# A change to a kernel

A Trainium2 kernel in raw Bass. Each change is traced through the code before it is run; then its result is given, and at the end why.

## The inputs

The reference program's inputs, by name, type and shape:

~~~text
L0_attn_x: float32 [4, 512, 256]
L0_attn_wq_codes: float32 [256, 2048]
L0_attn_wq_scales: float32 [8, 2048]
L0_attn_bq: float32 [2048]
L0_attn_wk_codes: float32 [256, 2048]
L0_attn_wk_scales: float32 [8, 2048]
L0_attn_bk: float32 [2048]
L0_attn_wv_codes: float32 [256, 2048]
L0_attn_wv_scales: float32 [8, 2048]
L0_attn_bv: float32 [2048]
L0_attn_wo_codes: float32 [2048, 256]
L0_attn_wo_scales: float32 [64, 256]
L0_attn_bo: float32 [256]
L0_ffn_router_w: float32 [64, 256]
L0_ffn_router_bias: float32 [64]
L0_ffn_gate_w: float32 [64, 64, 256]
L0_ffn_up_w: float32 [64, 64, 256]
L0_ffn_down_w: float32 [64, 256, 64]
L0_ffn_sh_gate_w: float32 [2, 256, 256]
L0_ffn_sh_up_w: float32 [2, 256, 256]
L0_ffn_sh_down_w: float32 [2, 256, 256]
~~~

## The kernel

This version passes the check below. Parts that the changes do not touch are left out, as marked.

~~~python
from contextlib import ExitStack
import numpy as np
import concourse.bass as bass
from concourse import mybir
F32 = mybir.dt.float32
F32R = mybir.dt.float32r
I32 = mybir.dt.int32
BF16 = mybir.dt.bfloat16
F16 = mybir.dt.float16
ACT = mybir.ActivationFunctionType
ALU = mybir.AluOpType
X = mybir.AxisListType.X
P = 128
D = 256
DC = D // P
# ... lines 16 to 19 left out
F = 64
CAP = 32
# ... lines 22 to 26 left out
EG = 4
NG = E // EG
# ... lines 29 to 66 left out
    def at(self, offset, name, shape, dt=F32):
        size = int(np.prod(shape[1:])) * (2 if dt in (BF16, F16) else 4)
        assert offset + size <= self.end, (name, offset, size, self.end)
        return self.nc.alloc_sbuf_tensor_at(name, shape, dt, offset=self.base + offset)
# ... lines 71 to 83 left out
def macaron_layer(nc, a, out):
    rows = nc.dram_tensor("rows", (N, ROW), F32).ap()
    zrows = [nc.dram_tensor(f"zrows{n}", (K * N + NG * P, D), F32).ap() for n in range(2)]
    with ExitStack() as ctx:
# ... lines 88 to 90 left out
        for k in range(2):
            xT.append(m.keep(f"xT{k}", [P, DC, N], F32R))
            xh.append(nc.alloc_sbuf_tensor_at(f"xh{k}", [P, DC, 2 * N], F16, offset=nc.sbuf_base - 4 * DC * N))
        ident, twice = m.keep("ident", [P, P]), m.keep("twice", [P, P])
        down_t = m.keep("down_t", [P, N // 2])
        rank_w = m.keep("rank_w", [P, P], BF16)
        selj = m.keep("selj", [E, EG, NG])
# ... lines 98 to 105 left out
        rw = m.keep("rw", [P, DC, 2 * E], F32R)
        pick = m.keep("pick", [P, E])
        gw = [m.keep(f"gw{k}", [P, DC, SH], F32R) for k in range(2)]
        uw = [m.keep(f"uw{k}", [P, DC, SH], F32R) for k in range(2)]
# ... lines 110 to 119 left out
        first = m.keep("first", [P, CAP])
        cand = m.keep("cand", [E, 2 * CAP])
        top = m.keep("top", [E, CAP])
# ... lines 123 to 140 left out
        A, Bm, C0, Dm, Em, Fm, SIZE = 0, 16384, 47104, 71680, 97344, 113728, 121920
# ... lines 142 to 154 left out
        z = [m.at(Bm + 4096 * s, f"z{s}", [P, 4 * D]) for s in range(ZS)]
        z_place = [Bm + 4096 * s for s in range(7)] + [Em + 4096 * s for s in range(3)] + [Fm, Fm + 4096] \
            + [A + 4096 * s for s in range(4)]
        zl = [m.at(o, f"zl{i}", [P, 4 * D]) for i, o in enumerate(z_place)]
        oT = [[m.at(Bm + 16384 + 4096 * s + 2048 * k, f"oT{k}_{s}", [P, S], F16) for k in range(2)] for s in range(2)]
        axn = m.at(Bm + 24576, "axn", [P, 4, D])
        sil = [m.at(C0 + 2048 * k, f"sil{k}", [P, CH]) for k in range(2)]
        hid = [m.at(C0 + 4096 + 2048 * k, f"hid{k}", [P, CH]) for k in range(2)]
        hT = [m.at(C0 + 8192 + 8192 * k, f"hT{k}", [P, SM, CH], F32R) for k in range(2)]
        h = [m.at(C0 + 2048 * s, f"h{s}", [P, 2, S], F16) for s in range(4)]
        pT = [m.at(C0 + 8192 + 8192 * s, f"pT{s}", [P, 2 * 4, S], F16) for s in range(2)]
        pr = [m.at(Em + 2048 * s, f"pr{s}", [P, S]) for s in range(4)]
        v = [[m.at(Em + 8192 + 4096 * s + 2048 * k, f"v{k}_{s}", [P, 4, 2 * HD], F16) for k in range(2)] for s in range(2)]
        keys = m.at(Dm + 4096, "keys", [P, N // 2])
        maskT = m.at(Dm + 10240, "maskT", [P, N // 2], BF16)
        shares = [m.at(Dm + 512 * t, f"shares{t}", [P, P]) for t in range(4)]
# ... lines 171 to 178 stand in the diff
        qT = [[m.at(Dm + 4096 * s + 2048 * k, f"qT{k}_{s}", [P, S], F16) for k in range(2)] for s in range(2)]
        kT = [[m.at(Dm + 8192 + 4096 * s + 2048 * k, f"kT{k}_{s}", [P, S], F16) for k in range(2)] for s in range(2)]
        vs = [m.at(Dm + 16384 + 2048 * s, f"vs{s}", [P, 2, 2 * HD]) for s in range(2)]
        junk = [m.at(Dm + 20480 + 1024 * s, f"junk{s}", [P, S], BF16) for s in range(2)]
        xn = [m.at((Fm, Fm + 4096, Em, Em + 4096)[s], f"xn{s}", [P, 4, D]) for s in range(4)]
        raw_cs = m.at(Fm, "raw_cs", [P, 2, 4, D])
        raw_g = m.at(C0 + 8192, "raw_g", [P, DC, SH])
        raw_u = m.at(C0 + 12288, "raw_u", [P, DC, SH])
        raw_d = m.at(C0 + 16384, "raw_d", [P, SM, D])
        raw_r = m.at(Dm + 8192, "raw_r", [P, DC, E])
        rank_f = m.at(Dm, "rank_f", [P, P])
        gate0, gate1, up0, up1, tb0, tb1, rl0, rl1 = m.banks(("gate0", "gate1", "up0", "up1", "tb0", "tb1", "rl0", "rl1"))
# ... lines 191 to 202 stand in the diff
        q = dict(zip(names.split(), sems))
        def several(name, count):
            group = [nc.alloc_semaphore(name=f"{name}{s}") for s in range(count)]
            sems.extend(group)
            return group
        x_in, rows_out, raw_in, xg_in = several("x_in", 4), several("rows_out", 4), several("raw_in", RAWS[0]), several("xg_in", XGS)
        z_out, z_in, zl_in, zeroed, bv_in = several("z_out", YS), several("z_in", ZS), several("zl_in", NT), several("zeroed", 2), several("bv_in", 2)
        p_turned = [several(f"p_turned{s}_", 4) for s in range(2)]
        @ctx.callback
        def _():
            nc.clear_and_free_semaphores(sems)
            nc.all_engine_barrier()
        block = ctx.enter_context(nc.Block())
        CONSTS, PACE, QK_AT = 12, 5, 9
        shared = ((raw_r, [rw[:, :, k * E:(k + 1) * E] for k in range(2)], "in_r"), (raw_g, [t[:] for t in gw], "in_g"),
                  (raw_u, [t[:] for t in uw], "in_u"), (raw_d, [t[:] for t in dw], "in_d"))
# ... lines 219 to 237 left out
        def gate_up_of(G, k, e):
            part = raw_at(G)[:, k * 2 * EG * F:(k + 1) * 2 * EG * F]
            return part.rearrange("p (w e f) -> p w e f", w=2, e=EG)[:, :, e, :]
        def down_of(G, e):
            return raw_at(G)[e % 2 * F:(e % 2 + 1) * F, 4 * D + e // 2 * D:4 * D + (e // 2 + 1) * D]
# ... lines 243 to 247 left out
        def _(pe):
# ... lines 249 to 262 left out
            def warm_y(lap, n):
                pe.wait_ge(q["y_sb"], NG * (lap + 1))
                keep_warm(rl1, n)
            def turn(C):
# ... lines 267 to 269 left out
                elif C == 4:
                    pe.wait_ge(q["y_sb"], NG)
# ... lines 272 to 281 left out
                for h in range(2):
                    if 0 < C < 4:
                        pe.wait_ge(q["lo_done"], 2 * (C - 1) + h + 1)
                    for t in range(2):
                        for d in range(DC):
                            ins = pe.transpose(turn_bank(C)[h][:, d * 2 * P + t * P:d * 2 * P + (t + 1) * P],
                                               xn_of(C)[:, 2 * h + t, d * P:(d + 1) * P], ident[:])
                    ins.then_inc(q["xt_turned"], 1)
            def router(C):
# ... lines 291 to 296 left out
                for d in range(DC):
                    for k, u in enumerate(xT):
                        ins = pe.matmul(rl[c % 2][:], rw[:, d, :], u[:, d, (C % NCH) * CH:(C % NCH + 1) * CH],
                                        start=(d == 0 and k == 0), stop=(d == DC - 1 and k == 1))
                ins.then_inc(q["lgT_done"], 1)
            def logits(C):
                c = chunk_of(C)
                pe.wait_ge(q["lgT_sb"], c + 1)
                pe.wait_ge(q["pick_ready"], 1)
                for t in range(4):
                    ins = pe.matmul(rl[c % 2][:, t * E:(t + 1) * E], lgT[:, t * P:(t + 1) * P], pick[:], start=True, stop=True)
                ins.then_inc(q["lg_done"], 1)
            def gate_up(n):
                lap, ch, mi = n // 16, n // SM % NCH, n % SM
                if n == 0:
                    pe.wait_ge(q["p_lo"], 3)
                elif n == 16:
                    pe.wait_ge(q["exp_done"], 4 * U)
                elif n == 17:
                    pe.wait_ge(q["v_sum"], U)
                if n % SM == 0:
# ... lines 318 to 324 stand in the diff
                    for d in range(DC):
                        ins = mm3(pe, bank[bank_of(n)][:], [u[:, d, mi * P:(mi + 1) * P] for u in wt],
                                  [u[:, d, ch * CH:(ch + 1) * CH] for u in xT], d == 0, d == DC - 1)
                ins.then_inc(q["gu_done"], 1)
            def expert_sums(c):
                pe.wait_ge(q["sum_ready"], 3)
                for t in range(4):
                    pe.wait_ge(zl_in[4 * (c - NCH) + t], 32)
                    for k in range(K):
                        pe.matmul(tb[t // 2][:, (t % 2) * D:(t % 2 + 1) * D], shares[t][:], zl[4 * (c - NCH) + t][:, k * D:(k + 1) * D],
                                  start=False, stop=False)
            def down(c):
                lap, final = c // NCH, c == 2 * NCH - 1
                if not final:
                    pe.wait_ge(q["hlo_done"], SM * (c + 1))
                if c == 0:
# ... lines 341 to 357 left out
            def turn_mask(lap):
                pe.wait_ge(q["mask_ready"], NCH * (lap + 1))
                pe.wait_ge(q["sh_done"], NCH * (lap + 1))
                for i in range(NT // 2):
                    ins = pe.transpose(rl[i // 4][:, (i % 4) * P:(i % 4 + 1) * P],
                                       mask[:, 2 * i:2 * i + 2, :].rearrange("p a e -> p (a e)"), ident[:])
# ... lines 364 to 371 left out
            def candidates(lap):
                pe.wait_ge(q["first_done"], lap + 1)
                for b in range(2):
                    ins = pe.matmul(rl0[0:E, b * CAP:(b + 1) * CAP], ident[:, b * E:(b + 1) * E], first[:],
                                    start=True, stop=True)
                ins.then_inc(q["cand_done"], 1)
            def table(lap):
                pe.wait_ge(q["top_done"], lap + 1)
                for j in range(EG):
                    ins = pe.matmul(rl1[j * CAP:(j + 1) * CAP, 0:NG], top[:], selj[:, j, :], start=True, stop=True)
                ins.then_inc(q["tab_done"], 1)
            def turn_expert(G):
                pe.wait_ge(xg_in[G % XGS], 16 * (G // XGS + 1))
                if G % NG == 0:
                    pe.wait_ge(q["hid_ready"], 16 * (G // NG) + AMID[0])
                pe.wait_ge(q["sb_x"], G)
                for k in range(DC):
                    ins = pe.transpose(b_x[:, k * P:(k + 1) * P], xg[G % XGS][:, k * P:(k + 1) * P], ident[:])
                ins.then_inc(q["turned"], 1)
            def expert_in(G):
                s = G % 2
                pe.wait_ge(*raw_landed(G))
# ... lines 394 to 420 stand in the diff
                b0, h = 2 * batch_of(u) * S, u % 2
                for d in range(DC):
                    ins = mm3(pe, bank[:], [t[:, 2 * n + d, h * HD:(h + 1) * HD] for t in w[pair_of(u) % 2]],
                              [t[:, d, b0:b0 + S] for t in xh], d == 0, d == DC - 1)
                return ins
            def queries(u):
                if u % (2 * B) == 0:
                    pe.wait_ge(q["aw_ready"], 4 * pair_of(u) + 1)
                if u < 2 * B:
                    pe.wait_ge(q["lo_done"], 2 * (4 + batch_of(u)) + 2)
                if u > 0:
                    pe.wait_ge(q["q_lo"], u)
                project(b_p0, 0, u).then_inc(q["q_done"], 1)
            def keys_of(u):
                if u % (2 * B) == 0:
                    pe.wait_ge(q["aw_ready"], 4 * pair_of(u) + 2)
# ... lines 437 to 441 left out
            def norm_qk(p):
                pe.wait_ge(q["qk_squared"], p + 1)
                if p == 0:
                    pe.wait_ge(q["ehid_done"], QK_AT)
# ... lines 446 to 451 left out
            def norm(p):
                pe.wait_ge(q["squared"], p + 1)
                if p == 0:
                    pe.wait_ge(q["ehid_done"], NG)
# ... lines 456 to 460 left out
            def values(n):
# ... lines 462 to 473 left out
                for t in range(2):
                    t0 = 2 * batch_of(n) * S + (2 * (n % 2) + t) * P
                    for d in range(DC):
                        ins = mm3(pe, b_v[:, t * D:(t + 1) * D], [u[:, d, t0:t0 + P] for u in xh],
                                  [u[:, 4 + d, :] for u in w[pair_of(n) % 2]], d == 0, d == DC - 1)
# ... lines 479 to 538 left out
            gate_up(2)
            logits(3)
            gate_up(3)
            turn_mask(0)
            rank(0)
            gate_up(4)
            gate_up(5)
            down(0)
            candidates(0)
            gate_up(6)
            table(0)
            gate_up(7)
            gate_up(8)
            turn_expert(0)
            turn_expert(1)
            expert_in(0)
# ... lines 555 to 621 stand in the diff
            gate_up(12)
            norm(0)
            warm_down(2, 6)
            gate_up(13)
            down(2)
            warm_y(0, 8)
            gate_up(14)
            turn(4)
            gate_up(15)
            keys_of(0)
            queries(0)
            values(0)
            queries(1)
            keys_of(1)
            scores(0, 0)
            scores(0, 1)
# ... lines 638 to 875 left out
            gate_up(20)
            turn(11)
            warm_out(9)
            router(11)
            logits(11)
            gate_up(21)
            turn_mask(1)
            rank(1)
            gate_up(22)
            down(4)
            gate_up(23)
            candidates(1)
            keep_warm(rl1, 9)
            table(1)
            gate_up(24)
            warm_down(5, 4)
# ... lines 892 to 961 stand in the diff
            down(6)
            gate_up(29)
            warm_y(1, 5)
            gate_up(30)
            gate_up(31)
            down(7)
        @block.scalar
        def _(act):
            def job(j):
                src, (hi, lo), sem = shared[j]
                act.wait_ge(q[sem], 16)
                act.activation(hi, src[:], ACT.Copy).then_inc(q["p_hi"], 1)
            def zero_out(piece):
                n = K * N // ZPIECES[0]
                act.wait_ge(q["chain"], 1)
                act.dma_start(zrows[0][piece * n:(piece + 1) * n, :].rearrange("(p a r) d -> p a (r d)", p=P, r=4),
                              zero[:].unsqueeze(1).broadcast_to([P, n // P // 4, 4 * D])).then_inc(zeroed[0], 16)
# ... lines 979 to 990 left out
            def high(C):
                for h in range(2):
                    qd = 2 * (C % 4) + h
                    act.wait_ge(q["xt_turned"], 2 * C + h + 1)
                    if 4 <= C < 8:
                        act.activation(halves_of(C, h)[0], turn_bank(C)[h][:].rearrange("p (c t) -> p c t", c=DC), ACT.Copy,
                                       scale=2.0).then_inc(q["hi_done"], 1)
                        continue
                    act.activation(xT[0][:, :, qd * 2 * P:(qd + 1) * 2 * P],
                                   turn_bank(C)[h][:].rearrange("p (c t) -> p c t", c=DC), ACT.Copy).then_inc(q["hi_done"], 1)
            def silu(n):
# ... lines 1002 to 1006 left out
                act.activation(sil[n % 2][:], gate[bank_of(n)][:], ACT.Silu).then_inc(q["sil_done"], 1)
            def hidden_high(n):
# ... lines 1009 to 1013 left out
                act.activation(hT[0][:, n % SM, :], hid[n % 2][:], ACT.Copy).then_inc(q["hhi_done"], 1)
            def logits_out(C):
# ... lines 1016 to 1020 left out
                    act.wait_ge(q["lg_done"], c)
                act.activation(lgT[:], rl[c % 2][:], ACT.Copy).then_inc(q["lgT_sb"], 1)
            def exp_weights(lap):
                act.wait_ge(q["sh_done"], NCH * (lap + 1))
                act.activation(ex[:], ex[:], ACT.Exp).then_inc(q["exp_done_w"], 1)
            def mask_out(lap):
                for b in range(2):
                    act.wait_ge(q["maskT_done"], 2 * lap + b + 1)
                    act.activation(maskT[:, b * 512:(b + 1) * 512], rl[b][:], ACT.Copy).then_inc(q["maskT_sb"], 1)
            def gathered(G):
                s = G % 2
                act.wait_ge(q["turned"], G + 1)
                if G >= 2:
                    act.wait_ge(q["act_done"], G - 1)
                act.activation(xgT[s][:], b_x.rearrange("p (k t) -> p k t", k=DC), ACT.Copy).then_inc(q["sb_x"], 1)
            def expert_silu(G):
# ... lines 1037 to 1048 stand in the diff
                if G >= YS:
                    act.wait_ge(z_out[G % YS], 16 * (G // YS))
                act.activation(y[G % YS][:], b_y, ACT.Copy, scale=ws[:, G % NG:G % NG + 1]).then_inc(q["y_sb"], 1)
            def queries(u):
                act.wait_ge(q["q_done"], u + 1)
                act.wait_ge(q["qk_ready"], pair_of(u) + 1)
                if u >= 2:
                    act.wait_ge(q["s_done"], 4 * (u - 1))
                act.activation(qT[u % 2][0][:], b_p0[:], ACT.Identity, bias=bqs[:, pair_of(u) % 2, u % 2:u % 2 + 1]
                               ).then_inc(q["q_hi"], 1)
            def keys_of(u):
                act.wait_ge(q["k_done"], u + 1)
                act.wait_ge(q["qk_ready"], pair_of(u) + 1)
                if u >= 2:
                    act.wait_ge(q["s_done"], 4 * (u - 1))
                act.activation(kT[u % 2][0][:], b_p1[:], ACT.Identity, bias=bks[:, pair_of(u) % 2, u % 2:u % 2 + 1]
                               ).then_inc(q["k_hi"], 1)
            def values(n):
                g, half = n // 2, n % 2
# ... lines 1068 to 1070 left out
                act.activation(v[g % 2][0][:, 2 * half:2 * half + 2, :].rearrange("p t f -> p (t f)"),
                               vs[half][:].rearrange("p t f -> p (t f)"), ACT.Copy).then_inc(q["v_hi"], 1)
# ... lines 1073 to 1082 left out
            def probs_high(u, i):
# ... lines 1084 to 1089 left out
                act.activation(h[n % 4][:, 0, :], pr[n % 4][:], ACT.Copy).then_inc(q["p_high"], 1)
            def outputs(u):
# ... lines 1092 to 1094 left out
                act.activation(oT[u % 2][0][:], b_o[:], ACT.Copy, scale=2.0 ** -OBITS).then_inc(q["o_hi"], 1)
# ... lines 1096 to 1146 left out
            silu(3)
            mask_out(0)
            hidden_high(2)
            hidden_high(3)
            zero_out(2)
            zero_out(3)
            exp_weights(0)
            silu(4)
            silu(5)
            hidden_high(4)
            hidden_high(5)
            silu(6)
            silu(7)
            gathered(0)
            gathered(1)
            expert_silu(0)
# ... lines 1163 to 1169 stand in the diff
            gathered(4)
            expert_out(0)
# ... lines 1172 to 1200 stand in the diff
            gathered(11)
            expert_silu(10)
# ... lines 1203 to 1233 stand in the diff
            squares(0)
            silu(12)
            hidden_high(11)
            silu(13)
            normalise(4)
            hidden_high(12)
            hidden_high(13)
            high(4)
            silu(14)
            squares_qk(1)
            silu(15)
            hidden_high(14)
            hidden_high(15)
            keys_of(0)
            queries(0)
            queries(1)
# ... lines 1250 to 1476 left out
            normalise(11)
            hidden_high(18)
            high(11)
            silu(19)
            silu(20)
            logits_out(11)
            exp_weights(1)
            mask_out(1)
            silu(21)
            hidden_high(19)
            hidden_high(20)
            silu(22)
            silu(23)
            hidden_high(21)
            hidden_high(22)
            hidden_high(23)
# ... lines 1493 to 1519 stand in the diff
            gathered(24)
# ... lines 1521 to 1564 stand in the diff
            silu(28)
            silu(29)
            hidden_high(28)
            hidden_high(29)
            silu(30)
            silu(31)
            hidden_high(30)
            hidden_high(31)
        @block.vector
        def _(dve):
            own = Chain(dve, q["chain"])
            def low_job(j):
                src, (hi, lo), sem = shared[j]
                dve.wait_ge(q["p_hi"], j + 1)
                dve.tensor_tensor(lo, src[:], f32(hi), ALU.subtract).then_inc(q["p_lo"], 1)
            def statistics(C):
# ... lines 1581 to 1583 left out
                elif C < 8:
                    dve.wait_ge(q["x_added"], 2 * (C - 4) + 2)
                    if C < 6:
                        dve.wait_ge(q["x_done"], 4 * (C - 4) + 4)
                    else:
                        dve.wait_ge(q["xp_done"], 4 * (C - 6) + 4)
# ... lines 1590 to 1599 left out
            def shift(C):
# ... lines 1601 to 1604 left out
                dve.scalar_tensor_tensor(out=nmr[:, t], in0=mv[:, t, 0], scalar=-1.0, in1=rstd[:, t], op0=ALU.mult,
                                         op1=ALU.mult).then_inc(q["nmr_ready"], 1)
            def low(C):
                for h in range(2):
                    qd = 2 * (C % 4) + h
                    dve.wait_ge(q["hi_done"], 2 * C + h + 1)
                    if 4 <= C < 8:
                        hi, lo = halves_of(C, h)
                        dve.scalar_tensor_tensor(out=lo, in0=turn_bank(C)[h][:].rearrange("p (c t) -> p c t", c=DC), scalar=2.0,
                                                 in1=hi, op0=ALU.mult, op1=ALU.subtract).then_inc(q["lo_done"], 1)
                        continue
                    hi, lo = (t[:, :, qd * 2 * P:(qd + 1) * 2 * P] for t in xT)
                    dve.tensor_tensor(lo, turn_bank(C)[h][:].rearrange("p (c t) -> p c t", c=DC), f32(hi), ALU.subtract
                                      ).then_inc(q["lo_done"], 1)
            def picks():
                dve.wait_ge(q["consts"], 2)
                dve.tensor_tensor(pick[:], ident[:, 0:E], ident[:, E:2 * E], ALU.add).then_inc(q["pick_ready"], 1)
# ... lines 1622 to 1626 left out
            def route(C):
# ... lines 1628 to 1633 left out
                own.did(dve.tensor_tensor(lgb[s][:, :, 0:E], lg, rbias[:].unsqueeze(1).broadcast_to([P, 4, E]), ALU.add))
                own.did(dve.tensor_reduce(mx[:, t], lg, X, ALU.max))
                own.wait()
                dve.tensor_tensor(ex[:, t, :], lg, mx[:, t].unsqueeze(2).broadcast_to([P, 4, E]), ALU.subtract
# ... lines 1638 to 1648 left out
            def hidden(n):
# ... lines 1650 to 1654 left out
                dve.tensor_tensor(hid[n % 2][:], up[bank_of(n)][:], sil[n % 2][:], ALU.mult).then_inc(q["hid_ready"], 1)
# ... lines 1656 to 1662 left out
            def range_weights(j):
                dve.wait_ge(q["qk_ready"], 1)
                codes = raw_of(j)[0]
                dve.tensor_scalar(codes, codes, qk_scale[:, j:j + 1].bitcast(F32), 1.0, ALU.mult, ALU.mult
# ... lines 1667 to 1675 left out
            def add_shared(c):
                if c == 2 * NCH - 1:
                    dve.wait_ge(q["x_done"], NT + 4)
                for o in range(2):
# ... lines 1680 to 1682 left out
                    dve.scalar_tensor_tensor(out=xs, in0=tb[o][:], scalar=0.5, in1=xs, op0=ALU.mult, op1=ALU.add
                                             ).then_inc(q["x_added"], 1)
            def sum_weights(lap):
                dve.wait_ge(q["w_ready"], lap + 1)
                if lap > 0:
                    dve.wait_ge(q["xp_done"], 8)
# ... lines 1689 to 1691 left out
            def spread_shares():
                dve.wait_ge(q["consts"], CONSTS + 3)
                dve.wait_ge(q["sum_ready"], 2)
                dve.wait_ge(q["turned"], 2 * NG)
                for t in range(4):
                    ins = dve.tensor_scalar(shares[t][:], twice[:], share[:, NT - 4 + t:NT - 3 + t], None, ALU.mult)
# ... lines 1698 to 1705 left out
            def first_keys(n):
                best8 = first[:, 8 * n:8 * n + 8]
                ins = dve.max(best8, keys[:])
                if n == CAP // 8 - 1:
# ... lines 1710 to 1715 left out
            def top_keys(lap):
                dve.wait_ge(q["cand_done"], lap + 1)
                own.did(dve.tensor_copy(cand[:], rl0[0:E, 0:2 * CAP]))
                own.wait()
                for n in range(CAP // 8):
                    best8 = top[:, 8 * n:8 * n + 8]
                    ins = dve.max(best8, cand[:])
                    if n == CAP // 8 - 1:
# ... lines 1724 to 1729 left out
            def indices(lap):
                dve.wait_ge(q["tab_done"], lap + 1)
                own.did(dve.tensor_scalar(slot_f[:], rl1[:, 0:NG], -1.0, RANK + 4.0 * N + 3.0, ALU.mult, ALU.add))
                own.wait()
                own.did(dve.tensor_tensor(slot_i[:], slot_f[:], dump[:], ALU.min))
                own.did(dve.tensor_scalar(slot_t[:], slot_f[:], float(K * N - 1), None, ALU.min))
                own.wait()
                dve.tensor_single_scalar(tok_i[:], slot_t[:], 2, ALU.arith_shift_right).then_inc(q["idx_ready"], 1)
            def slot_weights(G):
                s, g = G % 2, G % NG
                dve.wait_ge(xg_in[G % XGS], 16 * (G // XGS + 1))
                if G >= 2:
                    dve.wait_ge(q["ws_ready"], G - 1)
                own.did(dve.tensor_tensor(wtmp[s][:], xg[G % XGS][:, D:ROW], sel[:, 60 - EG * g:60 - EG * g + E], ALU.mult))
                own.wait()
                dve.tensor_reduce(ws[:, g:g + 1], wtmp[s][:], X, ALU.add).then_inc(q["ws_ready"], 1)
# ... lines 1746 to 1755 stand in the diff
                if lap == 0:
                    dve.wait_ge(z_in[I % ZS], 16 * (I // ZS + 1))
                else:
                    dve.wait_ge(zl_in[i], 32)
                own.did(dve.tensor_tensor(zi[:, 0:2 * D], zi[:, 0:2 * D], zi[:, 2 * D:4 * D], ALU.add))
                own.wait()
                own.did(dve.tensor_tensor(zi[:, 0:D], zi[:, 0:D], zi[:, D:2 * D], ALU.add))
                own.wait()
                dve.wait_ge(q["x_added"], 2 * (NCH * lap + i // 4 + 1))
                dve.wait_ge(q["sum_ready"], lap + 1)
                dve.scalar_tensor_tensor(out=x[:, i, :], in0=zi[:, 0:D], scalar=share[:, i:i + 1], in1=x[:, i, :], op0=ALU.mult,
                                         op1=ALU.add).then_inc(q["x_done"], 1)
            def queries(u):
                dve.wait_ge(q["q_hi"], u + 1)
                dve.wait_ge(q["qk_ready"], pair_of(u) + 1)
                dve.scalar_tensor_tensor(out=qT[u % 2][1][:], in0=b_p0[:], scalar=bqs[:, pair_of(u) % 2, u % 2:u % 2 + 1],
# ... lines 1772 to 1777 left out
            def scales_qk(p):
# ... lines 1779 to 1784 left out
                own.did(dve.tensor_scalar(qk_scale[:], qk_halves[:], -float(2 ** ZBITS), 203.0 * 2 ** ZBITS, ALU.mult, ALU.add))
                own.did(dve.tensor_scalar(qk_undo[:], qk_halves[:], float(2 ** ZBITS), 50.0 * 2 ** ZBITS, ALU.mult, ALU.add))
                own.wait()
                own.did(dve.scalar_tensor_tensor(out=kappa[:, s:s + 1], in0=qk_undo[:, 0:1].bitcast(F32), scalar=SCALE,
                                                 in1=qk_undo[:, 1:2].bitcast(F32), op0=ALU.mult, op1=ALU.mult))
                for scaled, b, k in ((bqs, bq, 0), (bks, bk, 1)):
                    own.did(dve.scalar_tensor_tensor(out=scaled[:, s, :], in0=b[:, 2 * p:2 * p + 2], scalar=2.0,
                                                     in1=qk_scale[:, k:k + 1].bitcast(F32).broadcast_to([P, 2]),
                                                     op0=ALU.mult, op1=ALU.mult))
                own.wait()
                dve.tensor_scalar(minus_kappa[:, s:s + 1], kappa[:, s:s + 1], -1.0, None, ALU.mult).then_inc(q["qk_ready"], 1)
            def scales(p):
# ... lines 1797 to 1802 left out
                own.did(dve.tensor_scalar(vo_scale[:, s, :], halves[:], -float(2 ** ZBITS), 202.0 * 2 ** ZBITS, ALU.mult, ALU.add))
                own.did(dve.tensor_scalar(vo_undo[:, s, :], halves[:], float(2 ** ZBITS), 51.0 * 2 ** ZBITS, ALU.mult, ALU.add))
                own.wait()
                own.did(dve.scalar_tensor_tensor(out=o_undo[:, s:s + 1], in0=vo_undo[:, s, 0:1].bitcast(F32), scalar=2.0 ** (OBITS + 1),
                                                 in1=vo_undo[:, s, 1:2].bitcast(F32), op0=ALU.mult, op1=ALU.mult))
                dve.tensor_scalar(bvb[s][:], bvb[s][:], vo_scale[:, s, 0:1].bitcast(F32), 2.0, ALU.mult, ALU.mult
                                  ).then_inc(q["scale_ready"], 1)
            def values(n):
# ... lines 1811 to 1815 left out
                dve.tensor_tensor(vs[n % 2][:], b_v[:].rearrange("p (t f) -> p t f", t=2),
                                  bvb[s][:].unsqueeze(1).broadcast_to([P, 2, 2 * HD]), ALU.add).then_inc(q["v_sum"], 1)
            def maxima(u, i):
# ... lines 1819 to 1826 left out
                dve.tensor_scalar(nmax[:, u % 2, i:i + 1], peaks[:, n % 2:n % 2 + 1], minus_kappa[:, s:s + 1],
                                  PBITS * float(np.log(2.0)), ALU.mult, ALU.add).then_inc(q["nmax_ready"], 1)
            def sums(u):
# ... lines 1830 to 1837 left out
                dve.tensor_tensor(rinv[:, u % 4, :], rsum_o[:], o_undo[:, s:s + 1].broadcast_to([P, 4]), ALU.mult).then_inc(q["rinv_ready"], 1)
            def outputs(u):
                dve.wait_ge(q["o_hi"], u + 1)
                dve.scalar_tensor_tensor(out=oT[u % 2][1][:], in0=b_o[:], scalar=2.0 ** -OBITS, in1=oT[u % 2][0][:],
                                         op0=ALU.mult, op1=ALU.subtract).then_inc(q["o_lo"], 1)
            def add(u, o):
# ... lines 1844 to 1848 left out
                for t in range(2):
                    i = 2 * o + t
                    xs = x[:, batch_of(u) * 4 + i, :]
                    ins = dve.scalar_tensor_tensor(out=xs, in0=b_out[:, t * D:(t + 1) * D],
                                                   scalar=rinv[:, u % 4, i:i + 1], in1=xs, op0=ALU.mult, op1=ALU.add)
                ins.then_inc(q["ax_added"], 1)
            def fills():
# ... lines 1856 to 1860 left out
                for e in range(EG):
                    own.did(dve.memset(sel[e * CAP:(e + 1) * CAP, 60 + e:61 + e], 0.5))
# ... lines 1863 to 2265 left out
        def _(pool):
# ... lines 2267 to 2288 left out
            def masked(lap):
                pool.wait_ge(q["exp_done_w"], lap + 1)
                pool.wait_ge(q["mask_ready"], NCH * (lap + 1))
                pool.tensor_tensor(ex[:], ex[:], mask[:], ALU.mult).then_inc(q["w_ready"], 1)
            def gather(G):
# ... lines 2294 to 2299 left out
                if g >= PACE:
                    pool.wait_ge(q["turned"], G - PACE + 1)
                if G >= XGS:
                    if g < PACE:
                        pool.wait_ge(q["turned"], G - XGS + 1)
                    pool.wait_ge(q["ws_ready"], G - XGS + 1)
# ... lines 2306 to 2308 left out
            def scatter(G):
# ... lines 2310 to 2312 left out
                pool.wait_ge(q["y_sb"], G + 1)
                pool.indirect_dma_start(out=zrows[lap], out_offset=bass.IndirectOffsetOnAxis(ap=slot_i[:, g:g + 1], axis=0),
                                        in_=y[G % YS][:], in_offset=None).then_inc(z_out[G % YS], 16)
            def combine(I):
                zi = z[I % ZS]
                pool.wait_ge(z_in[I % ZS], 16 * (I // ZS + 1))
                pool.tensor_tensor(zi[:, 0:2 * D], zi[:, 0:2 * D], zi[:, 2 * D:4 * D], ALU.add).then_inc(q["zp_chain"], 1)
                pool.wait_ge(q["zp_chain"], 3 * (I - 8) + 1)
                pool.tensor_tensor(zi[:, 0:D], zi[:, 0:D], zi[:, D:2 * D], ALU.add).then_inc(q["zp_chain"], 1)
                pool.wait_ge(q["zp_chain"], 3 * (I - 8) + 2)
                pool.wait_ge(q["x_added"], 2 * (I // 4 + 1))
                pool.wait_ge(q["sum_ready"], 1)
                pool.tensor_scalar(zi[:, 0:D], zi[:, 0:D], share[:, I:I + 1], 1.0, ALU.mult, ALU.mult).then_inc(q["zp_chain"], 1)
                pool.wait_ge(q["zp_chain"], 3 * (I - 8) + 3)
                pool.tensor_tensor(x[:, I, :], x[:, I, :], zi[:, 0:D], ALU.add).then_inc(q["xp_done"], 1)
            def scale_weights(p, j):
                codes, scales = raw_of(j)
                pool.wait_ge(q["aw_in"], 16 * (2 * p + j // 2 + 1))
                pool.tensor_tensor(codes, codes, scales, ALU.mult).then_inc(q["w_mul"], 1)
            def range_weights(p, j):
# ... lines 2333 to 2339 left out
                pool.tensor_scalar(codes, codes, scale, 1.0, ALU.mult, ALU.mult).then_inc(q["w_scaled"], 1)
# ... lines 2341 to 2344 left out
            def high_weights(p, j):
# ... lines 2346 to 2349 left out
                elif p == 1:
                    pool.wait_ge(q["x_done"], 8)
                    pool.wait_ge(q["xp_done"], 8)
# ... lines 2353 to 2359 left out
            def add_bias(b):
                pool.wait_ge(q["in_bo"], 16)
                pool.wait_ge(q["ax_added"], 2 * (2 * B * BIASED + 2 * b + 2))
                pool.tensor_tensor(x[:, 4 * b:4 * b + 4, :], x[:, 4 * b:4 * b + 4, :], bo[:].unsqueeze(1).broadcast_to([P, 4, D]),
# ... lines 2364 to 2368 left out
            def values(n):
                g, half = n // 2, n % 2
                pool.wait_ge(q["v_hi"], n + 1)
                hi, lo = (t[:, 2 * half:2 * half + 2, :].rearrange("p t f -> p (t f)") for t in v[g % 2])
                pool.tensor_tensor(lo, vs[half][:].rearrange("p t f -> p (t f)"), hi, ALU.subtract).then_inc(q["v_lo"], 1)
# ... lines 2374 to 2396 left out
            def identity():
                then(pool.memset(ident[:], 0.0))
                then(pool.affine_select(out=ident[:], in_=ident[:], compare_op=ALU.not_equal, fill=1.0,
# ... lines 2400 to 2411 left out
            def selectors():
                then(pool.iota(dump[:], [[P, NG]], base=K * N, channel_multiplier=1, allow_small_or_imprecise_dtypes=True))
                then(pool.memset(selj[:], 0.0))
                then(pool.affine_select(out=selj[:], in_=selj[:], compare_op=ALU.not_equal, fill=1.0, base=0,
                                        pattern=[[-1, EG], [-EG, NG]], channel_multiplier=1))
# ... lines 2417 to 2660 left out
        def _(sp):
            def load(G):
                if G == NG:
                    sp.wait_ge(q["out_done"], 2 * U)
                if G % NG >= RAWS[G // NG]:
                    sp.wait_ge(q["y_done"], G - RAWS[G // NG] + 1)
# ... lines 2667 to 2705 left out
            def load_z(I):
                lap, i = I // NT, I % NT
                if i == 0:
                    sp.wait_ge(q["y_done"], NG * (lap + 1))
                    for s in range(YS):
                        sp.wait_ge(z_out[s], 16 * len(range(s, NG * (lap + 1), YS)))
                if ZS <= I < 8 + ZS:
                    sp.wait_ge(q["x_done"], I - ZS + 1)
                elif 8 + ZS <= I < NT:
                    sp.wait_ge(q["xp_done"], I - ZS - 7)
# ... lines 2716 to 2753 left out
            def store_x(i):
                if i < 12:
                    sp.wait_ge(q["x_done"], 8 + i + 1)
# ... lines 2757 to 2759 left out
                sp.dma_start(out.rearrange("b (i p) d -> (b i) p d", p=P)[i, :, :], x[:, i, :]).then_inc(q["stored"], 16)
# ... lines 2761 to 2944 left out
            sp.wait_ge(q["stored"], 16 * NT)
NAMES = ("x wq_codes wq_scales wk_codes wk_scales wv_codes wv_scales wo_codes wo_scales bq bk bv bo".split(),
         "router_w router_bias gate_w up_w down_w sh_gate_w sh_up_w sh_down_w".split())
def laid_out(t):
    def lines(w):
        return w.reshape(-1, P, w.shape[-1]).transpose(1, 0, 2)
    def pairs(which):
        cols = [lines(t[w + which]).reshape(P, DC, PAIRS, 2 * HD).transpose(2, 0, 1, 3) for w in ("wq", "wk", "wv")]
        rows = t["wo" + which].reshape(PAIRS, 2, P, D).transpose(0, 2, 1, 3)
        return np.stack([np.concatenate([cols[0], cols[1]], 2), np.concatenate([cols[2], rows], 2)], 1)
    def grouped(w):
        return w.transpose(0, 2, 1).reshape(NG, EG, DC, P, F).transpose(0, 3, 2, 1, 4)
# ... lines 2957 to 2959 left out
    down = t["down_w"].reshape(NG, EG // 2, 2, D, F).transpose(0, 2, 4, 1, 3).reshape(NG, P, EG * P)
# ... lines 2961 to 2984 left out
~~~

## The check

Each version is built for the chip and then run in the instruction-level simulator with its race detector on. The run must end, and the outputs must be finite and agree with the reference within bounds. A version can fail by a data race, a semaphore race, a deadlock, NaN or inf, wrong values, a read of memory that it has not written, or a refusal by the build. The simulator fills memory that was never written with NaN and refuses most reads of bytes that still belong to an earlier tile. The race detector takes semaphore waits and drains, with what follows from them, as order. Queue order serves between TensorE's matmuls and transposes, except in the row-tile case below; on another engine it does not order a compute instruction's write after an earlier compute instruction's read, whatever the distance. It also counts as data races, when nothing orders them, two engines on one PSUM bank and 32-partition quadrant, reads included; two matmuls from different row tiles of one tiling mode into one bank and quadrant; and two Pool instructions in which different Q7 cores both read or both write the same 16 partitions, the cores being counted from each operand's start partition. A wait on an engine's compute instruction covers its earlier compute instructions. Most reads of SBUF or PSUM bytes last written under another tensor's name are refused, padding included.

## Change 1, to the kernel above

~~~diff
--- before.py
+++ after.py
@@ -171,8 +171,7 @@
         xg = [m.at(Dm + 12288 + 1280 * s if s < 4 else Dm + 1280 * (s - 4), f"xg{s}", [P, ROW]) for s in range(XGS)]
         xgT = [m.at(Dm + 17408 + 1024 * s, f"xgT{s}", [P, DC, P]) for s in range(2)]
         esil = [m.at(Dm + 19456 + 256 * s, f"esil{s}", [P, F]) for s in range(2)]
-        ehid = [m.at(Dm + 19968 + 512 * s, f"ehid{s}", [P, 2, F]) for s in range(2)]
-        ehT = [m.at(Dm + 20992 + 512 * s, f"ehT{s}", [P, P]) for s in range(2)]
+        ehT = [m.at(Dm + 19968 + 256 * s, f"ehT{s}", [P, F]) for s in range(4)]
         wtmp = [m.at(Dm + 22016 + 256 * s, f"wtmp{s}", [P, E]) for s in range(2)]
         ws = m.at(Dm + 22528, "ws", [P, NG])
         y = [m.at(Dm + 22592 + 1024 * s if s < 3 else Dm + 8192 + 1024 * (s - 3), f"y{s}", [P, D]) for s in range(YS)]
@@ -191,12 +190,12 @@
         b_s0, b_s1, b_s2, b_v, b_o, b_out, b_p0, b_p1 = m.banks(("b_s0", "b_s1", "b_s2", "b_v", "b_o", "b_out", "b_p0",
                                                                  "b_p1"))
         gate, up, tb, rl, b_s, b_p = ((gate0, gate1), (up0, up1), (tb0, tb1), (rl0, rl1), (b_s0, b_s1, b_s2), (b_p0, b_p1))
-        b_x, b_h, b_act, b_y = gate1[:, 0:D], up1[:, 0:P], rl0[:, 0:P], rl1[:, 0:D]
+        b_x, b_act, b_y = gate1[:, 0:D], (rl0[:, 0:P], up1[:, 0:P]), rl1[:, 0:D]
         ctx.enter_context(nc.psum_tensor("all_banks", [P, 8 * 512], F32))
         names = ("consts p_hi p_lo veps_ready rstd_ready nmr_ready xn_ready xt_turned hi_done lo_done "
                  "lgT_done lgT_sb pick_ready lg_done sh_done exp_done_w sum_ready w_ready w_out mask_ready maskT_done maskT_sb kidx_done keys_done "
                  "first_done cand_done top_done tab_done idx_ready gu_done sil_done hid_ready hhi_done hlo_done down_done x_added "
-                 "turned sb_x act_done esil_done ehid_done h_turned sb_h y_done y_sb ws_ready x_done xp_done zp_chain stored "
+                 "turned sb_x act_done esil_done ehid_done y_done y_sb ws_ready x_done xp_done zp_chain stored "
                  "chain aw_in w_mul w_hi aw_ready bo_added s_done nmax_ready exp_done rinv_ready p_split p_high pv_done q_done "
                  "q_hi q_lo k_done k_hi k_lo v_done v_sum v_hi v_lo o_hi o_lo out_done ax_added qk_squared qk_normed qk_ready w_scaled peak_ready squared normed scale_ready in_r in_g in_u in_d in_b in_rb in_bo")
         sems = [nc.alloc_semaphore(name=n) for n in names.split()]
@@ -318,7 +317,7 @@
                     pe.wait_ge(q["lo_done"], 2 * (ch + 8 * lap) + 2)
                 if n % 16 == AMID[-1] + 1:
                     pe.wait_ge(q["sb_x"], NG * (lap + 1))
-                    pe.wait_ge(q["sb_h"], NG * (lap + 1))
+                    pe.wait_ge(q["ehid_done"], NG * (lap + 1))
                 if n >= 2:
                     pe.wait_ge(q["hid_ready"], piece_ahead(n) + 1)
                 for bank, wt in ((gate, gw), (up, uw)):
@@ -394,27 +393,27 @@
                 pe.wait_ge(q["sb_x"], G + 1)
                 if G % NG == 0:
                     pe.wait_ge(q["idx_ready"], G // NG + 1)
-                if G > 0:
-                    pe.wait_ge(q["ehid_done"], G)
-                if G == QK_AT:
+                if G > 1:
+                    pe.wait_ge(q["ehid_done"], G - 1)
+                if G >= QK_AT and G % 2 == 0:
                     pe.wait_ge(q["qk_ready"], 1)
-                for k in range(DC):
-                    for e in range(EG):
-                        ins = pe.matmul(b_act[e * CAP:(e + 1) * CAP, :], xgT[s][:, k, e * CAP:(e + 1) * CAP],
-                                        gate_up_of(G, k, e), start=(k == 0), stop=(k == DC - 1))
+                for wt in range(2):
+                    for pair in range(EG // 2):
+                        for k in range(DC):
+                            for half in range(2):
+                                e = 2 * pair + half
+                                ins = pe.matmul(b_act[s][half * F:(half + 1) * F, F * wt + CAP * pair:F * wt + CAP * (pair + 1)],
+                                                gate_up_of(G, k, e)[:, wt, :], xgT[s][:, k, e * CAP:(e + 1) * CAP],
+                                                start=(k == 0), stop=(k == DC - 1))
                 ins.then_inc(q["act_done"], 1)
-            def expert_hidden(G):
-                pe.wait_ge(q["ehid_done"], G + 1)
-                pe.wait_ge(q["sb_h"], G)
-                pe.transpose(b_h, ehid[G % 2][:].rearrange("p h f -> p (h f)"), ident[:]).then_inc(q["h_turned"], 1)
             def expert_out(G):
                 s = G % 2
-                pe.wait_ge(q["sb_h"], G + 1)
+                pe.wait_ge(q["ehid_done"], G + 1)
                 if G % NG == 0:
                     pe.wait_ge(q["idx_ready"], G // NG + 1)
                 pe.wait_ge(q["y_sb"], G)
                 for e in range(EG):
-                    ins = pe.matmul(b_y[e * CAP:(e + 1) * CAP, :], ehT[s][e % 2 * F:(e % 2 + 1) * F, e * CAP:(e + 1) * CAP],
+                    ins = pe.matmul(b_y[e * CAP:(e + 1) * CAP, :], ehT[G % 4][e % 2 * F:(e % 2 + 1) * F, e // 2 * CAP:(e // 2 + 1) * CAP],
                                     down_of(G, e), start=True, stop=True)
                 ins.then_inc(q["y_done"], 1)
             def project(bank, n, u):
@@ -555,67 +554,51 @@
             turn_expert(2)
             expert_in(1)
             turn_expert(3)
-            expert_hidden(0)
             expert_in(2)
             expert_out(0)
             turn_expert(4)
             expert_in(3)
-            expert_hidden(1)
             turn_expert(5)
             expert_in(4)
             turn_expert(6)
-            expert_hidden(2)
             expert_out(1)
             gate_up(9)
             expert_in(5)
-            expert_hidden(3)
             expert_out(2)
-            expert_hidden(4)
             turn_expert(7)
             expert_in(6)
             expert_out(3)
-            expert_hidden(5)
             turn_expert(8)
             expert_in(7)
             expert_out(4)
             turn_expert(9)
             expert_in(8)
             expert_out(5)
-            expert_hidden(6)
             turn_expert(10)
-            expert_hidden(7)
             norm_qk(0)
             down(1)
-            expert_hidden(8)
             expert_out(6)
             expert_in(9)
             turn_expert(11)
             expert_out(7)
             expert_in(10)
-            expert_hidden(9)
             turn_expert(12)
             expert_in(11)
             expert_out(8)
             expert_in(12)
             turn_expert(13)
-            expert_hidden(10)
             expert_out(9)
             expert_in(13)
             turn_expert(14)
             expert_out(10)
             turn_expert(15)
-            expert_hidden(11)
             gate_up(10)
-            expert_hidden(12)
-            expert_hidden(13)
             expert_out(11)
             expert_in(14)
             expert_out(12)
-            expert_hidden(14)
             expert_out(13)
             expert_in(15)
             expert_out(14)
-            expert_hidden(15)
             expert_out(15)
             gate_up(11)
             warm_down(2, 5)
@@ -892,70 +875,54 @@
             turn_expert(16)
             expert_in(16)
             turn_expert(17)
-            expert_hidden(16)
             turn_expert(18)
             expert_in(17)
             expert_out(16)
             turn_expert(19)
             expert_in(18)
-            expert_hidden(17)
             turn_expert(20)
-            expert_hidden(18)
             expert_in(19)
             expert_out(17)
-            expert_hidden(19)
             turn_expert(21)
             expert_in(20)
             expert_out(18)
             turn_expert(22)
             expert_in(21)
             expert_out(19)
-            expert_hidden(20)
             turn_expert(23)
             down(5)
-            expert_hidden(21)
             expert_in(22)
             expert_out(20)
             turn_expert(24)
             expert_in(23)
             expert_out(21)
-            expert_hidden(22)
             turn_expert(25)
             gate_up(25)
-            expert_hidden(23)
             expert_out(22)
             expert_in(24)
             turn_expert(26)
             expert_out(23)
             expert_in(25)
-            expert_hidden(24)
             turn_expert(27)
             expert_out(24)
             expert_in(26)
-            expert_hidden(25)
             gate_up(26)
-            expert_hidden(26)
             turn_expert(28)
             expert_in(27)
             expert_out(25)
             turn_expert(29)
-            expert_hidden(27)
             expert_in(28)
             expert_out(26)
             turn_expert(30)
-            expert_hidden(28)
             expert_in(29)
             expert_out(27)
             expert_in(30)
             expert_out(28)
-            expert_hidden(29)
             gate_up(27)
-            expert_hidden(30)
             turn_expert(31)
             expert_out(29)
             expert_in(31)
             expert_out(30)
-            expert_hidden(31)
             expert_out(31)
             warm_y(1, 1)
             gate_up(28)
@@ -1037,12 +1004,7 @@
                 act.wait_ge(q["act_done"], G + 1)
                 if G >= 2:
                     act.wait_ge(q["ehid_done"], G - 1)
-                act.activation(esil[G % 2][:], b_act[:, 0:F], ACT.Silu).then_inc(q["esil_done"], 1)
-            def expert_hidden(G):
-                act.wait_ge(q["h_turned"], G + 1)
-                if G >= 2:
-                    act.wait_ge(q["y_done"], G - 1)
-                act.activation(ehT[G % 2][:], b_h, ACT.Copy).then_inc(q["sb_h"], 1)
+                act.activation(esil[G % 2][:], b_act[G % 2][:, 0:F], ACT.Silu).then_inc(q["esil_done"], 1)
             def expert_out(G):
                 act.wait_ge(q["y_done"], G + 1)
                 act.wait_ge(q["ws_ready"], G + 1)
@@ -1163,7 +1125,6 @@
             gathered(2)
             hidden_high(6)
             expert_silu(1)
-            expert_hidden(0)
             expert_silu(2)
             gathered(3)
             silu(8)
@@ -1172,29 +1133,21 @@
             hidden_high(7)
             expert_silu(3)
             gathered(5)
-            expert_hidden(1)
             squares_qk(0)
             gathered(6)
             expert_silu(4)
-            expert_hidden(2)
             expert_out(1)
-            expert_hidden(3)
             expert_silu(5)
             expert_out(2)
-            expert_hidden(4)
             gathered(7)
             expert_silu(6)
             expert_out(3)
             expert_silu(7)
             gathered(8)
             expert_out(4)
-            expert_hidden(5)
             gathered(9)
             expert_silu(8)
-            expert_hidden(6)
             expert_out(5)
-            expert_hidden(7)
-            expert_hidden(8)
             gathered(10)
             expert_out(6)
             expert_silu(9)
@@ -1203,31 +1156,24 @@
             expert_out(7)
             expert_silu(11)
             gathered(12)
-            expert_hidden(9)
             silu(9)
             expert_out(8)
             expert_silu(12)
             gathered(13)
             expert_out(9)
-            expert_hidden(10)
             expert_silu(13)
             gathered(14)
             hidden_high(8)
-            expert_hidden(11)
             gathered(15)
             hidden_high(9)
             expert_out(10)
-            expert_hidden(12)
             expert_out(11)
             expert_silu(14)
             silu(10)
-            expert_hidden(13)
             expert_out(12)
             expert_out(13)
             expert_silu(15)
-            expert_hidden(14)
             expert_out(14)
-            expert_hidden(15)
             hidden_high(10)
             expert_out(15)
             silu(11)
@@ -1493,27 +1439,21 @@
             gathered(16)
             expert_silu(16)
             gathered(17)
-            expert_hidden(16)
             gathered(18)
             expert_silu(17)
             gathered(19)
             expert_silu(18)
-            expert_hidden(17)
-            expert_hidden(18)
             expert_out(16)
             expert_silu(19)
             gathered(20)
             expert_out(17)
             gathered(21)
-            expert_hidden(19)
             expert_silu(20)
             expert_out(18)
             gathered(22)
-            expert_hidden(20)
             expert_out(19)
             expert_silu(21)
             silu(24)
-            expert_hidden(21)
             gathered(23)
             expert_silu(22)
             expert_out(20)
@@ -1521,44 +1461,34 @@
             gathered(25)
             expert_out(21)
             expert_silu(23)
-            expert_hidden(22)
             silu(25)
-            expert_hidden(23)
             expert_out(22)
             expert_silu(24)
             gathered(26)
             expert_out(23)
             expert_silu(25)
-            expert_hidden(24)
             expert_out(24)
-            expert_hidden(25)
             expert_silu(26)
             hidden_high(24)
             hidden_high(25)
             gathered(27)
-            expert_hidden(26)
             gathered(28)
             expert_silu(27)
             silu(26)
             expert_out(25)
             gathered(29)
             expert_silu(28)
-            expert_hidden(27)
             expert_out(26)
-            expert_hidden(28)
             gathered(30)
             expert_silu(29)
             expert_out(27)
             expert_out(28)
-            expert_hidden(29)
             expert_silu(30)
             hidden_high(26)
             gathered(31)
-            expert_hidden(30)
             expert_out(29)
             expert_silu(31)
             expert_out(30)
-            expert_hidden(31)
             silu(27)
             expert_out(31)
             hidden_high(27)
@@ -1746,10 +1676,9 @@
             def expert_hidden(G):
                 s = G % 2
                 dve.wait_ge(q["esil_done"], G + 1)
-                if G >= 2:
-                    dve.wait_ge(q["h_turned"], G - 1)
-                dve.tensor_tensor(ehid[s][:], b_act[:, F:2 * F].unsqueeze(1).broadcast_to([P, 2, F]),
-                                  esil[s][:].unsqueeze(1).broadcast_to([P, 2, F]), ALU.mult).then_inc(q["ehid_done"], 1)
+                if G >= 4:
+                    dve.wait_ge(q["y_done"], G - 3)
+                dve.tensor_tensor(ehT[G % 4][:], b_act[s][:, F:2 * F], esil[s][:], ALU.mult).then_inc(q["ehid_done"], 1)
             def combine(I):
                 lap, i = I // NT, I % NT
                 zi = (z[I % ZS], zl[i])[lap]
~~~

### Trace

1. The diff, hunk by hunk.
 - SBUF: `ehid` (2 × 512 B at Dm+19968) and the old `ehT` (2 × 512 B at Dm+20992) go. The new `ehT` is four [128, 64] fp32 tiles, 256 B each, at Dm+19968..20992.
 - PSUM: `b_h` goes. `b_act` becomes a pair, rl0[:, 0:128] and up1[:, 0:128]. Semaphores `h_turned` and `sb_h` go.
 - `gate_up` at n % 16 == AMID[-1]+1 waits on `ehid_done` in place of `sb_h`.
 - `expert_in`: ehid_done G-1, qk_ready for even G ≥ 9, and a new loop with weights stationary. The PE `expert_hidden` goes. `expert_out` waits `ehid_done` and reads ehT[G % 4].
 - PE and ACT streams lose all `expert_hidden` calls. ACT's `expert_silu` reads b_act[G % 2].
 - DVE `expert_hidden` writes ehT[G % 4], and waits y_done G-3.

2. Shapes. The stationary operand is `gate_up_of(G, k, e)[:, wt, :]`, [128, 64]. The moving operand is `xgT[s][:, k, e*CAP:(e+1)*CAP]`, [128, 32]. The result is [64, 32], at partitions 0..63 or 64..127 and columns 64·wt + 32·pair. For e=3, wt=1 that is partitions 64..127, columns 96..127. Contraction is the full 128 rows, and the 64 columns start at 0 or 64, which are legal column positions. Across e and wt, all 128 × 128 cells are written.

3. Do the accumulation groups destroy each other? For wt=0, pair=0 the order is k0/half0 (start), k0/half1 (start), k1/half0, k1/half1. Two groups are open in one bank. The Trainium skill's PSUM page states that a first matmul clears written bits in the whole 2 KiB bank, but only on the quadrants it writes. Half 0 writes quadrants 0 and 1, half 1 writes 2 and 3, so neither clears the other. The next pair's start clears bits over finished columns, whose data stays. The last matmul is wt=1, pair=1, k=1, half=1, and it carries act_done. All use the same full row tile, so no row-tile conflict arises.

4. Meaning of the values. Partition half·64+f, column 32·pair+t holds expert 2·pair+half. Columns 0..63 are gate and 64..127 up. SiLU reads 0:F and DVE multiplies by F:2F. The output reads `ehT[G % 4][e % 2 * F:..., e // 2 * CAP:...]`: e=3 takes partitions 64..127, columns 32..63, which matches. `down_of` starts at the same partitions. `b_y` gets quadrant e per expert, as before. DVE has one PSUM input and one SBUF input, a legal form.

5. PSUM reuse inside the phase. expert_in(2) writes rl0 and waits ehid_done 1, so hidden(0) has read rl0; silu(0) precedes it through esil_done. expert_in(9) writes up1 and waits 8, i.e. hidden(7). expert_in(31) waits 30, i.e. hidden(29). SiLU G+1 and hidden G run on different banks. SiLU's esil[G % 2] still waits ehid_done G-1. Each reuse is ordered.

6. Is up1 free when expert_in(1) enters it? turn_expert(0) earlier on PE waits hid_ready AMID[0] before touching gate1, and hidden(n) reads up in the same bank as gate's SiLU. `bank_of` and AMID are not printed. Old `b_h` occupied up1 across the same phase, and the first write now follows turn_expert(0) and turn_expert(1) on PE. On leaving, `pe.wait_ge(q["ehid_done"], NG * (lap + 1))` replaces the wait for ACT's last read of up1. The last readers are now SiLU and hidden of G=15 or 31, and ehid_done 16 or 32 covers both.

7. Does norm_qk collide? Its body is not printed. It waits ehid_done 9, so G=8 has left rl0. The old wait of expert_in(9) on qk_ready guarded rl0. Now G=9 uses up1, and G=10, the next rl0 writer, waits qk_ready. In the old stream PE's expert_hidden(8) wrote up1 after norm_qk with no qk_ready wait, which agrees with the result not lying in up1.

8. ehT reuse. hidden(4) rewrites slot 0 and waits y_done 1, so expert_out(0) has finished. hidden(16) waits 13, covering G=12. hidden(31) waits 28, covering G=27. Each reader waits ehid_done G+1. All [128, 64] values are written before any reading.

9. Can the y_done wait create a cycle? hidden(G) already needs expert_in(G) through SiLU. On PE, expert_out(G-4) stands ahead of expert_in(G): out0 before in4, out5 before in9, out11 before in15, out16 before in20, out27 before in31. The new wait is thus already implied.

10. PE and ACT orders by hand. Start: in1 needs gathered(1); turn 3 needs gathered(2), which is before SiLU 1 on ACT. Middle: out7 needs y_sb 7, given by ACT expert_out(6) before SiLU 9; in10 then lets SiLU 10 run before ACT expert_out(7). Lap 1: out28 needs y_sb 28, supplied by ACT expert_out(27), before SiLU 30; in31 needs ehid_done 30 from SiLU 29. No cycle. Other waits were only weakened: ehid_done G became G-1, and qk_ready moved from 9 to 10. DVE's call order is not printed, but it gains no constraint by step 9.

11. Bytes. The new range Dm+19968..20992 equals the old `ehid` range. vs[1] covers 18432..20480 and junk0 20480..21504, so both overlap it. Does attention overwrite ehT while PE still reads? DVE's values(1) writes vs[1] after a product of PE issued after expert_out(15), and PE's matmuls complete in program order. Old ehT, at 20992 and up, was also read by expert_out and lay under junk0 and junk1. At lap 1, hidden(16..19) write the bytes that old hidden(16..17) wrote, on the same engine after act_done. gathered still waits act_done G-1 before refilling xgT.

12. Weighing. No fault is met in the printed lines. A leftover use of `sb_h` or `h_turned` in unprinted lines cannot be excluded. The riskiest new access is expert_in's write into up1, closed on entry by turn_expert's hid_ready wait, between trips by ehid_done G-1 and on exit by ehid_done NG·(lap+1). The forecast is that the version passes.

Verdict before the run: it passes the check (chance of passing: 84 in 100).

### Result

The version passed the check.

## Why change 1 passed

A near version deadlocked:

~~~text
DeadlockException: Deadlock detected!
simulate(): machine quiescent with 17 timeline(s) still parked — deadlock:
  core 0 I-11077: parked on SemWait { wait: SyncWait { sync_type: semaphore, id: 141, ant_name: Some("y_done"), wait_mode: sem_ge_imm, wait_value: Some(7), wait_reg: None }, receive_overhead_ns: 7 }
  core 0 I-15053: parked on SemWait { wait: SyncWait { sync_type: semaphore, id: 142, ant_name: Some("y_sb"), wait_mode: sem_ge_imm, wait_value: Some(7), wait_reg: None }, receive_overhead_ns: 8 }
[cut]
~~~

From that version to this one:

~~~diff
--- before.py
+++ after.py
@@ -172,5 +172,5 @@
         xgT = [m.at(Dm + 17408 + 1024 * s, f"xgT{s}", [P, DC, P]) for s in range(2)]
         esil = [m.at(Dm + 19456 + 256 * s, f"esil{s}", [P, F]) for s in range(2)]
-        ehT = [m.at(Dm + 20992 + 256 * s, f"ehT{s}", [P, F]) for s in range(2)]
+        ehT = [m.at(Dm + 19968 + 256 * s, f"ehT{s}", [P, F]) for s in range(4)]
         wtmp = [m.at(Dm + 22016 + 256 * s, f"wtmp{s}", [P, E]) for s in range(2)]
         ws = m.at(Dm + 22528, "ws", [P, NG])
@@ -414,5 +414,5 @@
                 pe.wait_ge(q["y_sb"], G)
                 for e in range(EG):
-                    ins = pe.matmul(b_y[e * CAP:(e + 1) * CAP, :], ehT[s][e % 2 * F:(e % 2 + 1) * F, e // 2 * CAP:(e // 2 + 1) * CAP],
+                    ins = pe.matmul(b_y[e * CAP:(e + 1) * CAP, :], ehT[G % 4][e % 2 * F:(e % 2 + 1) * F, e // 2 * CAP:(e // 2 + 1) * CAP],
                                     down_of(G, e), start=True, stop=True)
                 ins.then_inc(q["y_done"], 1)
@@ -1677,7 +1677,7 @@
                 s = G % 2
                 dve.wait_ge(q["esil_done"], G + 1)
-                if G >= 2:
-                    dve.wait_ge(q["y_done"], G - 1)
-                dve.tensor_tensor(ehT[s][:], b_act[s][:, F:2 * F], esil[s][:], ALU.mult).then_inc(q["ehid_done"], 1)
+                if G >= 4:
+                    dve.wait_ge(q["y_done"], G - 3)
+                dve.tensor_tensor(ehT[G % 4][:], b_act[s][:, F:2 * F], esil[s][:], ALU.mult).then_inc(q["ehid_done"], 1)
             def combine(I):
                 lap, i = I // NT, I % NT
~~~

The riskiest wait is in DVE `expert_hidden`: `dve.wait_ge(q["y_done"], G - 3)`. `norm_qk(0)` on PE waits `q["ehid_done"], QK_AT`, that is 9, so it needs hidden(8). On PE, `expert_out(6)` comes after `norm_qk(0)` and `down(1)`.

In the near version two `ehT` slots forced `G - 1`, so hidden(8) needed y_done 7, the increment of `expert_out(6)`. PE held that behind `norm_qk(0)`: a cycle. The message shows a wait on y_done 7, likely hidden(8) or ACT's `expert_out(6)`, which waits for the same value. The wait on y_sb 7 is likely Pool's `scatter(6)`, downstream. The PE wait is not among the lines of the message shown, so the cycle comes from the code.

Four slots make hidden(8) need y_done 5. `expert_out(4)` precedes `expert_in(8)` on PE, which precedes `norm_qk(0)`. Each `expert_out(G-4)` likewise precedes `expert_in(G)`, which hidden(G) already needs through SiLU, so the new wait adds no dependency. Before the change hidden(8) waited on `h_turned` 7, and PE's `expert_hidden(6)`, which gives it, stood before `norm_qk(0)`. The deciding rule comes from the code: a wait must not need an instruction queued behind a PE wait that it feeds.

On a chip. No chip run of this version is shown, and a pass in the simulator leaves that open.

The trace in hindsight. The forecast was right. Step 9 decided it: out(G-4) stands ahead of in(G) on PE for every G from 4 to 31, so the y_done wait is already implied. It did not name `norm_qk(0)`, the place where a shorter slot distance locks; step 7 had noted its wait on ehid_done 9. Step 6 leaned on the unprinted `AMID` and `bank_of`, step 7 inferred the bank of `norm_qk` from the old stream, and step 11 assumed the unprinted waits of `values`. The pass settles for the checker's run the doubt of step 12 about a leftover `sb_h` or `h_turned`, and those three places as well.

To carry over. When a removed stage makes a buffer's reuse wait for a later consumer, check for each trip that this consumer stands on its queue ahead of every wait fed by the reusing instruction, one-off waits such as `norm_qk(0)` included; the slot count sets how far back the wait reaches.
